# A change to a kernel

A Trainium2 kernel in raw Bass. Each change is traced through the code before it is run; then its result is given, and at the end why.

## The inputs

The reference program's inputs, by name, type and shape:

~~~text
x: float32 [16, 128, 256]
ctx_1024: float32 [16, 128, 128]
fside_BxSx2_0: float32 [16, 128, 2]
L0_xattn_Wq: float32 [256, 256]
L0_xattn_Wkv: float32 [128, 512]
L0_xattn_Wout: float32 [256, 256]
L0_xattn_bout: float32 [256]
L0_ffn_gate_w: float32 [32, 256]
L0_ffn_w_gate_up: float32 [32, 256, 352]
L0_ffn_w_down: float32 [32, 176, 256]
L0_ffn_ws_gate_up: float32 [256, 704]
L0_ffn_ws_down: float32 [352, 256]
~~~

## The kernel

This version passes the check below. Parts that the changes do not touch are left out, as marked.

~~~python
from contextlib import ExitStack
import numpy as np
import concourse.bass as bass
from concourse import mybir
ALU = mybir.AluOpType
ACT = mybir.ActivationFunctionType
AX = mybir.AxisListType
F32 = mybir.dt.float32
F16 = mybir.dt.float16
U32 = mybir.dt.uint32
P = 128
NB, D, DC = 16, 256, 128
NH, HD = 32, 8
QUADS, SLOT = NH // 4, 32
DK = D // P
MAXROW = 3 * HD
SCALE = float(1.0 / np.sqrt(np.float32(HD)))
EPS = 1e-5
TWO_PI = 6.283185
BIG = 12582912.0
NE, INNER, TOPK, CAP = 32, 176, 6, 48
GROUPS, TOPG = 8, 3
SHARED = 2 * INNER
ROUTE_SCALE = 16.0
HALF, LOT = NE // 2, 4
IH = INNER // 2
T = NB * P
COUNT_ACT = 4
class Batch:
    def __init__(self, half, par):
        self.half, self.par = half + par // 2, par % 2
        self.n = 2 * self.half + self.par
    def __add__(self, k):
        return Batch(self.half, self.par + k) if k >= 0 or self.par + k >= 0 else Batch(self.half - 1, self.par + k + 2)
def at_least(eng, sem, count):
    if not isinstance(count, int) or count > 0:
        eng.wait_ge(sem, count)
def build(nc, x, ctx_in, pos, wq, wkv, wout, bout, gate_w, w_gu, w_dn, ws_gu, ws_dn, out):
    with ExitStack() as es:
        def keep(name, shape, dt=F32):
            return es.enter_context(nc.sbuf_tensor(name, shape, dt))
        def sem(name):
            return es.enter_context(nc.semaphore(name))
        X = keep("X", [P, NB, D])
# ... lines 45 to 49 left out
class Ring:
    def __init__(self, nc, keep, sem, w_gu, w_dn):
# ... lines 52 to 55 left out
        self.w_dn = w_dn.rearrange("e (p m) n -> p e m n", m=2)
    def load(self, eng, half, lot):
        a, e = lot * LOT, half * HALF + lot * LOT
        for k in range(LOT):
            eng.dma_start(self.gu[:, a + k, :, :], self.w_gu[:, e + k]).then_inc(self.lot_in[lot], 16)
        eng.dma_start(self.dn[:, a:a + LOT, :, :], self.w_dn[:, e:e + LOT]).then_inc(self.lot_in[lot], 16)
    LOADS = 16 * 5
def attention(nc, sem, X, identf, st2, ring, x, ctx_in, pos, wq, wkv, wout, bout):
    with ExitStack() as es:
        def sb(name, shape, dt=F32):
            return es.enter_context(nc.sbuf_tensor(name, shape, dt))
        POS = sb("POS", [P, NB, 2])
        WQ = sb("WQ", [P, DK, D])
        WKV = sb("WKV", [P, 2 * D])
        WO = sb("WO", [P, DK, D])
        BO = sb("BO", [P, D])
        identh = sb("identh", [P, P], F16)
        CT = [sb(f"CT{i}", [P, DC]) for i in range(2)]
        xn = sb("xn", [P, D])
        xcT = [sb(f"xcT{i}", [P, 3, P]) for i in range(2)]
        t1 = sb("t1", [P, 2 * D])
        t2 = sb("t2", [P, 2 * D])
        rot = sb("rot", [P, 2 * D])
        tokst = sb("tokst", [P, 2, NH, SLOT], F16)
        qst = [sb(f"qst{i}", [P, QUADS, P], F16) for i in range(2)]
        kT = sb("kT", [P, QUADS, P], F16)
        kz = [sb(f"kz{i}", [P, 4, QUADS, P], F16) for i in range(2)]
        V = [sb(f"V{i}", [P, NH, SLOT]) for i in range(2)]
        mx = [sb(f"mx{i}", [P, 2, 4], F16) for i in range(2)]
        mxs = [sb(f"mxs{i}", [8, P], F16) for i in range(2)]
        pw = [sb(f"pw{i}", [P, 4 * P]) for i in range(2)]
        OT = [sb(f"OT{i}", [P, 4, P]) for i in range(2)]
        rec = sb("rec", [P, 2, NH // 2])
        attn = sb("attn", [P, D])
        attnT = sb("attnT", [P, DK, P])
# ... lines 91 to 96 left out
        RC = sb("RC", [P, NB, 4, 2])
        RS = sb("RS", [P, NB, 4, 2])
        bank = [es.enter_context(nc.psum_tensor(f"bank{i}", [P, 512], F32)) for i in range(8)]
        SB, STB, OB, M0, M1 = bank[0:2], bank[2:4], bank[4:6], bank[6], bank[7]
        x_in = [sem(f"x_in{i}") for i in range(4)]
        pos_in, w_in, bo_in = sem("pos_in"), sem("w_in"), sem("bo_in")
        ctx_in_s = [sem(f"ctx_in{i}") for i in range(2)]
        consts, consts2 = sem("consts"), sem("consts2")
        stat1, mv1_ok, std1, rs1_ok = sem("stat1"), sem("mv1_ok"), sem("std1"), sem("rs1_ok")
        turn_s, sin_s, rope_tab = sem("turn_s"), sem("sin_s"), sem("rope_tab")
        xn_ok, x_biased = sem("xn_ok"), sem("x_biased")
        xcT_mm, xcT_ok = sem("xcT_mm"), sem("xcT_ok")
        qk_mm, rope_ok, rot_ok, hi_ok, tokst_ok = sem("qk_mm"), sem("rope_ok"), sem("rot_ok"), sem("hi_ok"), sem("tokst_ok")
        qstT_mm, kstT_mm, qst_ok, kT_ok = sem("qstT_mm"), sem("kstT_mm"), sem("qst_ok"), sem("kT_ok")
        kz_in = [sem(f"kz_in{i}") for i in range(2)]
        v_mm, v_ok = sem("v_mm"), sem("v_ok")
        s_mm, max_ok, mxT_mm, mxs_ok = sem("s_mm"), sem("max_ok"), sem("mxT_mm"), sem("mxs_ok")
        mr_in = [sem(f"mr_in{i}") for i in range(2)]
        st_mm, exp_ok, pv_mm, OT_ok = sem("st_mm"), sem("exp_ok"), sem("pv_mm"), sem("OT_ok")
        ob_mm, rec_ok, attn_ok = sem("ob_mm"), sem("rec_ok"), sem("attn_ok")
        attnT_mm, attnT_ok, wo_mm, x1_ok, st2_ok = (sem(n) for n in ("attnT_mm", "attnT_ok", "wo_mm", "x1_ok", "st2_ok"))
        xr = x.rearrange("b p d -> p b d")
        def periods(eng, period):
            period(Batch(-1, 1))
            period(Batch(0, 0))
            period(Batch(0, 1))
            with eng.Fori(0, 6) as i:
                for u in range(2):
                    period(Batch(i, 2 + u))
            for n in (14, 15, 16):
                period(Batch(n // 2, n % 2))
        def inside(b, lo=0, hi=NB - 1):
            return not isinstance(b.n, int) or lo <= b.n <= hi
        block = es.enter_context(nc.Block())
        @block.sync
        def _(sp):
            sp.dma_start(POS[:, :, :], pos.rearrange("b p a -> p b a")).then_inc(pos_in, 16)
            for c in range(4):
                sp.dma_start(X[:, 4 * c:4 * c + 4, :], xr[:, 4 * c:4 * c + 4, :]).then_inc(x_in[c], 16)
                if c == 0:
                    sp.dma_start(CT[0][:, :], ctx_in[0]).then_inc(ctx_in_s[0], 16)
                    sp.dma_start(WQ[:, :, :], wq.rearrange("(c p) n -> p c n", p=P)).then_inc(w_in, 16)
                    sp.dma_start(WKV[:, :], wkv).then_inc(w_in, 16)
                    sp.dma_start(WO[:, :, :], wout.rearrange("(c p) n -> p c n", p=P)).then_inc(w_in, 16)
                    sp.dma_start(BO[:, :], bout.rearrange("(a n) -> a n", a=1).broadcast_to([P, D])).then_inc(bo_in, 16)
            sp.wait_ge(consts, 8)
            def period(b):
                m2 = b + 2
                if inside(m2):
                    at_least(sp, xcT_mm, b.n + 1)
                    sp.wait_ge(consts, 8)
                    sp.dma_start(CT[m2.par][:, :], ctx_in[m2.n]).then_inc(ctx_in_s[m2.par], 16)
                m1 = b + 1
                if inside(m1):
                    at_least(sp, kT_ok, m1.n + 1)
                    for j in range(4):
                        sp.dma_start(kz[m1.par][32 * j:32 * j + 32, j, :, :],
                                     kT[32 * j:32 * j + 32, :, :]).then_inc(kz_in[m1.par], 16)
                for g in (1, 3, 5, 7):
                    who, half = (b, (g + 3) // 2) if g < 5 else (m1, (g - 5) // 2)
                    if inside(who):
                        k = 4 * who.n + half
                        sp.wait_ge(mxs_ok, k + 1)
                        dst = qst[who.par][MAXROW:P:SLOT, 2 * half:2 * half + 2, :]
                        for q in range(2):
                            sp.dma_start(dst[:, q, :], mxs[half % 2][4 * q:4 * q + 4, :]).then_inc(mr_in[half % 2], 16)
            periods(sp, period)
        @block.gpsimd
        def _(pool):
            pool.memset(identf[:, :], 0.0).then_inc(consts, 1)
            pool.memset(identh[:, :], 0.0).then_inc(consts, 1)
            for i in range(2):
                pool.memset(kz[i][:, :, :, :], 0.0).then_inc(consts, 1)
                pool.memset(V[i][:, :, HD + 1:SLOT], 0.0).then_inc(consts, 1)
                pool.memset(V[i][:, :, HD:HD + 1], 1.0).then_inc(consts, 1)
            pool.wait_ge(consts, 2)
            for m in (identf, identh):
                pool.affine_select(out=m[:, :], in_=m[:, :], compare_op=ALU.not_equal, fill=1.0, base=0,
                                   pattern=[[-1, P]], channel_multiplier=1).then_inc(consts2, 1)
            pool.memset(tokst[:, :, :, MAXROW:SLOT], 0.0).then_inc(consts2, 1)
            pool.wait_ge(consts2, 3)
            pool.memset(tokst[:, 1, :, MAXROW:MAXROW + 1], 1.0).then_inc(consts2, 1)
            def split(m):
                at_least(pool, rope_ok, m.n + 1)
                at_least(pool, tokst_ok, 2 * m.n)
                pool.tensor_tensor(rot[:, :], t1[:, :], t2[:, :], ALU.add).then_inc(rot_ok, 1)
                pool.wait_ge(consts2, 4)
                at_least(pool, rot_ok, m.n + 1)
                at_least(pool, kstT_mm, m.n)
                r4 = rot[:, :].rearrange("p (w h d) -> p w h d", w=2, d=HD)
                pool.tensor_copy(tokst[:, :, :, 0:HD], r4).then_inc(hi_ok, 1)
                at_least(pool, hi_ok, m.n + 1)
                pool.wait_ge(consts2, 4)
                hi = tokst[:, :, :, 0:HD]
                for w in range(2):
                    a = (2 - w) * HD
                    pool.tensor_tensor(tokst[:, w, :, a:a + HD], r4[:, w], hi[:, w], ALU.subtract)
                    a = (1 + w) * HD
                    ins = pool.tensor_copy(tokst[:, w, :, a:a + HD], hi[:, w])
                    ins.then_inc(tokst_ok, 1)
            def add_bias(m):
                at_least(pool, xn_ok, m.n + 1)
                pool.tensor_tensor(X[:, m.n, :], X[:, m.n, :], BO[:, :], ALU.add).then_inc(x_biased, 1)
            pool.wait_ge(bo_in, 16)
            add_bias(Batch(0, 0))
            split(Batch(0, 0))
            def period(b):
                if inside(b + 2):
                    add_bias(b + 2)
                    split(b + 2)
            periods(pool, period)
        @block.scalar
        def _(act):
            for lot in range(HALF // LOT):
                ring.load(act, 0, lot)
            act.wait_ge(turn_s, 5)
            act.activation(ang[:, :, :, :, :], turns[:, :, :, :, :], ACT.Sin, scale=TWO_PI).then_inc(sin_s, 1)
            act.wait_ge(mv1_ok, 2)
            act.activation(rs1[:, :, 0], nb1[:, :, 0], ACT.Sqrt).then_inc(std1, 1)
            def norm(m):
                act.wait_ge(rs1_ok, 2)
                at_least(act, xcT_mm, m.n)
                act.activation(xn[:, :], X[:, m.n, :], ACT.Identity, bias=nb1[:, m.n, :],
                               scale=rs1[:, m.n, :]).then_inc(xn_ok, 1)
            def evac_xcT(m):
                at_least(act, xcT_mm, m.n + 1)
                at_least(act, v_mm, m.n - 1)
                act.copy(xcT[m.par][:, :, :], M1[:, 0:3 * P].rearrange("p (c t) -> p c t", c=3)).then_inc(xcT_ok, 1)
            norm(Batch(0, 0))
            evac_xcT(Batch(0, 0))
            def period(b):
                m1, m2, o = b + 1, b + 2, b + -1
                for g in range(QUADS):
                    if inside(b):
                        act.wait_ge(st_mm, QUADS * b.n + g + 1)
                        at_least(act, pv_mm, QUADS * b.n + g - 1)
                        act.activation(pw[g % 2][:, :], STB[g % 2][:, :], ACT.Exp, scale=SCALE).then_inc(exp_ok, 1)
                    if g == 0 and inside(m1):
                        at_least(act, qstT_mm, m1.n + 1)
                        at_least(act, st_mm, QUADS * b.n)
                        act.copy(qst[m1.par][:, :, :], M0[:, :].bitcast(F16).rearrange("p (q t) -> p q t", q=QUADS)).then_inc(qst_ok, 1)
                    if g == 1:
                        if inside(m1):
                            at_least(act, kstT_mm, m1.n + 1)
                            if inside(b):
                                act.wait_ge(kz_in[b.par], 64 * (b.half + 1))
                            act.copy(kT[:, :, :], M1[:, :].bitcast(F16).rearrange("p (q t) -> p q t", q=QUADS)).then_inc(kT_ok, 1)
                        if inside(m2):
                            norm(m2)
                        if inside(o):
                            evac_OT(o, 1)
                    if g == 3 and inside(m2):
                        evac_xcT(m2)
                    if g == 4 and inside(m1):
                        at_least(act, v_mm, m1.n + 1)
                        at_least(act, pv_mm, QUADS * b.n)
                        act.copy(V[m1.par][:, :, 0:HD], M0[:, 0:D].rearrange("p (h d) -> p h d", d=HD)).then_inc(v_ok, 1)
                    if g == 5 and inside(b):
                        evac_OT(b, 0)
                    if g == 6 and inside(o):
                        act.wait_ge(attnT_mm, o.n + 1)
                        at_least(act, wo_mm, o.n)
                        act.copy(attnT[:, :, :], M0[:, D:2 * D].rearrange("p (c t) -> p c t", c=DK)).then_inc(attnT_ok, 1)
            def evac_OT(m, half):
                act.wait_ge(pv_mm, QUADS * m.n + 4 * half + 4)
                at_least(act, ob_mm, 2 * m.n + half - 1)
                act.copy(OT[half][:, :, :], OB[half][:, :].rearrange("p (q t) -> p q t", q=4)).then_inc(OT_ok, 1)
            periods(act, period)
        @block.vector
        def _(dve):
# ... lines 267 to 272 left out
            dve.wait_ge(turn_s, 4)
            dve.tensor_scalar(ang[:, :, :, :, :], turns[:, :, :, :, :], BIG, BIG, ALU.add, ALU.subtract).then_inc(rope_tab, 1)
            dve.wait_ge(rope_tab, 1)
            dve.tensor_tensor(turns[:, :, :, :, :], turns[:, :, :, :, :], ang[:, :, :, :, :], ALU.subtract).then_inc(turn_s, 1)
            for c in range(4):
                dve.wait_ge(x_in[c], 16)
# ... lines 279 to 289 left out
            for r in range(2):
                dve.tensor_copy(RC[:, :, :, r], cos)
                dve.tensor_scalar(RS[:, :, :, r], sin, -1.0 if r == 0 else 1.0, None, ALU.mult).then_inc(rope_tab, 1)
            dve.wait_ge(std1, 1)
            dve.reciprocal(rs1[:, :, 0], rs1[:, :, 0]).then_inc(rs1_ok, 1)
# ... lines 295 to 297 left out
            dve.wait_ge(rope_tab, 3)
            def rope(m):
                at_least(dve, qk_mm, m.n + 1)
                at_least(dve, rot_ok, m.n)
                qk = M1[:, :].rearrange("p (x a r) -> p x a r", a=4, r=2)
                o1 = t1[:, :].rearrange("p (x a) -> p x a", a=8)
                o2 = t2[:, :].rearrange("p (x a r) -> p x a r", a=4, r=2)
                rc = RC[:, m.n].rearrange("p a r -> p (a r)").unsqueeze(1).broadcast_to([P, 2 * NH, 8])
                dve.tensor_tensor(o1, M1[:, :].rearrange("p (x a) -> p x a", a=8), rc, ALU.mult)
                for r in range(2):
                    rs = RS[:, m.n, :, r].unsqueeze(1).broadcast_to([P, 2 * NH, 4])
                    ins = dve.tensor_tensor(o2[:, :, :, r], qk[:, :, :, 1 - r], rs, ALU.mult)
                ins.then_inc(rope_ok, 1)
            rope(Batch(0, 0))
            def row_max(m, u):
                dve.wait_ge(s_mm, QUADS * m.n + u + 1)
                if not (isinstance(m.n, int) and 4 * m.n + u // 2 < 2):
                    dve.wait_ge(mxT_mm, 4 * m.n + u // 2 - 1)
                dve.tensor_reduce(mx[u // 2 % 2][:, u % 2, :], SB[u % 2][:, :].rearrange("p (j t) -> p j t", j=4),
                                  axis=AX.X, op=ALU.max, negate=True).then_inc(max_ok, 1)
            def evac_max(m, half):
                k = 4 * m.n + half
                dve.wait_ge(mxT_mm, k + 1)
                at_least(dve, mr_in[half % 2], 32 * (2 * m.n + half // 2))
                dve.tensor_copy(mxs[half % 2][:, :], SB[1][0:8, 0:P // 2].bitcast(F16)).then_inc(mxs_ok, 1)
            def normalise(m, half):
                at_least(dve, ob_mm, 2 * m.n + half + 1)
                ob = OB[half][:, :].rearrange("p (h s) -> p h s", s=SLOT)
                at_least(dve, attn_ok, 2 * m.n + half)
                dve.reciprocal(rec[:, half, :], ob[:, :, HD]).then_inc(rec_ok, 1)
                at_least(dve, attnT_mm, m.n)
                dve.wait_ge(rec_ok, 2 * m.n + half + 1)
                dve.tensor_tensor(attn[:, half * P:half * P + P].rearrange("p (h d) -> p h d", d=HD), ob[:, :, 0:HD],
                                  rec[:, half, :].unsqueeze(2).broadcast_to([P, NH // 2, HD]), ALU.mult).then_inc(attn_ok, 1)
            def period(b):
                m1, m2, o = b + 1, b + 2, b + -1
                for g in range(QUADS):
                    who, u = (b, g + 5) if g < 3 else (m1, g - 3)
                    if inside(who):
                        row_max(who, u)
                    if g % 2 == 1:
                        who, half = (b, (g + 3) // 2) if g < 5 else (m1, (g - 5) // 2)
                        if inside(who):
                            evac_max(who, half)
                    if g == 0 and inside(o):
                        normalise(o, 0)
                    if g == 3 and inside(o):
                        normalise(o, 1)
                    if g == 5 and inside(m2):
                        rope(m2)
                    if g == 7 and inside(o):
                        dve.wait_ge(wo_mm, o.n + 1)
                        dve.wait_ge(x_biased, o.n + 1)
                        dve.tensor_tensor(X[:, o.n, :], M0[:, 0:D], X[:, o.n, :], ALU.add).then_inc(x1_ok, 1)
                        dve.wait_ge(x1_ok, o.n + 1)
                        dve.wait_ge(rope_tab, 3)
                        dve.bn_stats(st2[:, o.n, :], X[:, o.n, :]).then_inc(st2_ok, 1)
            periods(dve, period)
        @block.tensor
        def _(pe):
            pe.wait_ge(consts2, 4)
            pe.wait_ge(consts, 8)
            def transpose_xc(m):
                at_least(pe, xn_ok, m.n + 1)
                pe.wait_ge(ctx_in_s[m.par], 16 * (m.half + 1))
                at_least(pe, kT_ok, m.n - 1)
                for c in range(DK):
                    pe.transpose(M1[:, c * P:c * P + P], xn[:, c * P:c * P + P], identf[:, :])
                pe.transpose(M1[:, DK * P:DK * P + P], CT[m.par][:, :], identf[:, :]).then_inc(xcT_mm, 1)
            def project_qk(m):
                at_least(pe, xcT_ok, m.n + 1)
                for c in range(DK):
                    pe.matmul(M1[:, 0:D], xcT[m.par][:, c, :], WQ[:, c, :], start=(c == 0), stop=(c == DK - 1))
                pe.matmul(M1[:, D:2 * D], xcT[m.par][:, DK, :], WKV[:, 0:D], start=True, stop=True).then_inc(qk_mm, 1)
            def transpose_stacks(m):
                at_least(pe, tokst_ok, 2 * m.n + 2)
                at_least(pe, v_ok, m.n)
                at_least(pe, x1_ok, m.n - 2)
                for q in range(QUADS):
                    ins = pe.transpose(M0[:, q * 64:q * 64 + 64].bitcast(F16), tokst[:, 0, 4 * q:4 * q + 4, :], identh[:, :])
                ins.then_inc(qstT_mm, 1)
                at_least(pe, rope_ok, m.n + 1)
                for q in range(QUADS):
                    ins = pe.transpose(M1[:, q * 64:q * 64 + 64].bitcast(F16), tokst[:, 1, 4 * q:4 * q + 4, :], identh[:, :])
                ins.then_inc(kstT_mm, 1)
            def project_v(m):
                at_least(pe, qst_ok, m.n + 1)
                pe.matmul(M0[:, 0:D], xcT[m.par][:, DK, :], WKV[:, D:2 * D], start=True, stop=True).then_inc(v_mm, 1)
            def logits_q(m, u):
                if u == 0:
                    at_least(pe, qst_ok, m.n + 1)
                    pe.wait_ge(kz_in[m.par], 64 * (m.half + 1))
                at_least(pe, max_ok, QUADS * m.n + u - 1)
                if u % 2:
                    at_least(pe, mxs_ok, 4 * m.n + u // 2)
                pe.matmul(SB[u % 2][:, :], qst[m.par][:, u, :], kz[m.par][:, :, u, :], start=True, stop=True).then_inc(s_mm, 1)
            def transpose_max(m, half):
                pe.wait_ge(max_ok, QUADS * m.n + 2 * half + 2)
                pe.transpose(SB[1][0:8, 0:P // 2].bitcast(F16), mx[half % 2][:, :, :], identh[:, :]).then_inc(mxT_mm, 1)
            def logits_k(m, g):
                at_least(pe, exp_ok, QUADS * m.n + g - 1)
                if g % 2 == 0:
                    half = g // 2
                    pe.wait_ge(mr_in[half % 2], 32 * (2 * m.n + half // 2 + 1))
                for j in range(4):
                    ins = pe.matmul(STB[g % 2][:, j * P:j * P + P], kz[m.par][:, j, g, :], qst[m.par][:, g, :],
                                    start=True, stop=True)
                ins.then_inc(st_mm, 1)
            def weigh_values(m, g):
                pe.wait_ge(exp_ok, QUADS * m.n + g + 1)
                if g == 0:
                    at_least(pe, v_ok, m.n + 1)
                if g % 4 == 0:
                    at_least(pe, attn_ok, 2 * m.n + g // 4 - 1)
                for j in range(4):
                    ins = pe.matmul(OB[g // 4][32 * j:32 * j + 32, (g % 4) * P:(g % 4) * P + P], V[m.par][:, 4 * g + j, :],
                                    pw[g % 2][:, j * P:j * P + P], start=True, stop=True, tile_position=(0, 32 * j))
                ins.then_inc(pv_mm, 1)
            def transpose_outputs(m, half):
                pe.wait_ge(OT_ok, 2 * m.n + half + 1)
                for q in range(4):
                    ins = pe.transpose(OB[half][:, q * P:q * P + P], OT[half][:, q, :], identf[:, :])
                ins.then_inc(ob_mm, 1)
            def transpose_attn(m):
                pe.wait_ge(attn_ok, 2 * m.n + 2)
                pe.wait_ge(v_ok, min(m.n + 3, NB) if isinstance(m.n, int) else m.n + 3)
                for c in range(DK):
                    ins = pe.transpose(M0[:, D + c * P:D + c * P + P], attn[:, c * P:c * P + P], identf[:, :])
                ins.then_inc(attnT_mm, 1)
            def project_out(m):
                pe.wait_ge(attnT_ok, m.n + 1)
                for c in range(DK):
                    ins = pe.matmul(M0[:, 0:D], attnT[:, c, :], WO[:, c, :], start=(c == 0), stop=(c == DK - 1))
                ins.then_inc(wo_mm, 1)
            pe.wait_ge(w_in, 48)
            transpose_xc(Batch(0, 0))
            project_qk(Batch(0, 0))
            def period(b):
                m1, m2, o = b + 1, b + 2, b + -1
                for g in range(QUADS):
                    if inside(b):
                        logits_k(b, g)
                    who, u = (b, g + 5) if g < 3 else (m1, g - 3)
                    if inside(who):
                        logits_q(who, u)
                    if g % 2 == 1:
                        who, half = (b, (g + 3) // 2) if g < 5 else (m1, (g - 5) // 2)
                        if inside(who):
                            transpose_max(who, half)
                    if g == 0 and inside(o):
                        weigh_values(o, QUADS - 1)
                    if g > 0 and inside(b):
                        weigh_values(b, g - 1)
                    if g == 0 and inside(m1):
                        transpose_stacks(m1)
                    if g == 2:
                        if inside(m2):
                            transpose_xc(m2)
                        if inside(o):
                            transpose_outputs(o, 1)
                    if g == 3 and inside(m1):
                        project_v(m1)
                    if g == 4 and inside(m2):
                        project_qk(m2)
                    if g == 5 and inside(o):
                        transpose_attn(o)
                    if g == 7:
                        if inside(o):
                            project_out(o)
                        if inside(b):
                            transpose_outputs(b, 0)
            periods(pe, period)
def mixture(nc, sem, X, identf, st2, ring, gate_w, ws_gu, ws_dn, out):
    G4, R = 4, CAP // 4
    FC = [(0, 128), (128, 128), (256, SHARED - 256)]
    ROW = D + NE
    with ExitStack() as es:
        def sb(name, shape, dt=F32):
            return es.enter_context(nc.sbuf_tensor(name, shape, dt))
        table = nc.dram_tensor("table", (T, ROW), F32, kind="Internal").ap()
# ... lines 478 to 484 left out
        WSG = sb("WSG", [P, DK, 2 * SHARED])
        WSD = sb("WSD", [P, 3, D])
# ... lines 487 to 522 left out
        dst = sb("dst", [CAP, NE], U32)
# ... lines 524 to 530 left out
        bank = [es.enter_context(nc.psum_tensor(f"mbank{i}", [P, 512], F32)) for i in range(8)]
        GU, DN, TB, LG = bank[0:4], bank[4], bank[5:7], bank[7]
        EB, YB = bank[0:3], bank[3:5]
# ... lines 534 to 548 left out
        def _(sp):
            sp.dma_start(gw[:, :], gate_w).then_inc(gw_in, 16)
            sp.dma_start(WSG[:, :, :], ws_gu.rearrange("(c p) f -> p c f", p=P)).then_inc(w2_in, 16)
            sp.dma_start(WSD[:, 0:2, :], ws_dn[0:256].rearrange("(c p) n -> p c n", p=P)).then_inc(w2_in, 16)
            sp.dma_start(WSD[0:FC[2][1], 2, :], ws_dn[256:SHARED]).then_inc(w2_in, 16)
            sp.wait_ge(zero_ok, 1)
            sp.dma_start(out[T:T + CAP, :], zero[:, :]).then_inc(zero_in, 16)
            for m in range(NB):
                sp.wait_ge(h_ok, m + 1)
                sp.dma_start(table[m * P:m * P + P, 0:D], h[m % 2][:, :]).then_inc(h_in[m % 2], 16)
            for m in range(NB):
                if m == 4:
                    sp.wait_ge(wt_ok, 1)
                    sp.dma_start(table[:, D:ROW].rearrange("(b p) e -> p b e", p=P), wt[:, :, :]).then_inc(wt_in, 16)
                sp.wait_ge(ro_ok, m + 1)
                sp.dma_start(out[m * P:m * P + P, :], ro[m % 2][:, :]).then_inc(ro_in[m % 2], 16)
            for lot in range(HALF // LOT):
                sp.wait_ge(y_mm, LOT * (lot + 1))
                ring.load(sp, 1, lot)
        @block.gpsimd
        def _(pool):
            pool.memset(zero[:, :], 0.0).then_inc(zero_ok, 1)
            pool.memset(tri[:, :], 1.0).then_inc(mc_ok, 1)
            pool.memset(ones4[:, :], 1.0).then_inc(mc2_ok, 1)
            pool.wait_ge(mc_ok, 1)
            pool.affine_select(out=tri[:, 0:P], in_=tri[:, 0:P], compare_op=ALU.is_ge, fill=0.0, base=0,
                               pattern=[[1, P]], channel_multiplier=-1).then_inc(mc2_ok, 1)
            pool.iota(io8[:, :], [[1, GROUPS]], base=0, channel_multiplier=0, allow_small_or_imprecise_dtypes=True).then_inc(mc2_ok, 1)
            pool.iota(io32[:, :], [[1, NE]], base=0, channel_multiplier=0, allow_small_or_imprecise_dtypes=True).then_inc(mc2_ok, 1)
            pool.iota(io48[:, :], [[1, CAP]], base=0, channel_multiplier=0, allow_small_or_imprecise_dtypes=True).then_inc(mc2_ok, 1)
            pool.iota(pcol[:, :], [[0, 1]], base=0, channel_multiplier=1, allow_small_or_imprecise_dtypes=True).then_inc(mc2_ok, 1)
            for g in range(G4):
                rows = slice(NE * g, NE * g + NE)
                pool.wait_ge(mc2_ok, 6 + 2 * g)
                pool.iota(thr[rows, :], [[1, R]], base=R * g, channel_multiplier=0, allow_small_or_imprecise_dtypes=True).then_inc(mc2_ok, 1)
                pool.iota(own[rows, :], [[1, NE]], base=0, channel_multiplier=-1, allow_small_or_imprecise_dtypes=True).then_inc(mc2_ok, 1)
            for r in range(R):
                if r == 0:
                    pool.wait_ge(toki_ok, 1)
                    for i in range(2):
                        pool.wait_ge(h_in[i], 16 * (NB // 2))
                    pool.wait_ge(wt_in, 16)
                pool.indirect_dma_start(xg[:, r, :], None, table[:, :], bass.IndirectOffsetOnAxis(ap=toki[:, r:r + 1], axis=0)
                                        ).then_inc(xg_in[r], 16)
            pool.wait_ge(zero_in, 16)
            for i in range(2):
                pool.wait_ge(ro_in[i], 16 * (NB // 2))
            def add(e, s):
                pool.wait_ge(ys_ok, e + 1)
                pool.wait_ge(ix_ok, e + 1)
                at_least(pool, add_in, 16 * e)
                pool.indirect_dma_start(out[:, :], bass.IndirectOffsetOnAxis(ap=ix[s % 3][:, 0:1], axis=0), ys[s % 3][:, :], None,
                                        compute_op=ALU.add).then_inc(add_in, 16)
            for e in range(NE):
                add(e, e)
            pool.wait_ge(add_in, 16 * NE)
        @block.scalar
        def _(act):
            act.wait_ge(mv2_ok, 2)
            act.activation(rs2[:, :], nb2[:, :], ACT.Sqrt).then_inc(std2, 1)
            act.wait_ge(gwT_mm, 1)
            act.copy(gwT[:, :, :], TB[0][:, 0:DK * NE].rearrange("p (c e) -> p c e", c=DK)).then_inc(gwT_ok, 1)
            act.wait_ge(rs2_ok, 2)
            for m in range(NB):
                at_least(act, hT_mm, m - 1)
                at_least(act, h_in[m % 2], 16 * (m // 2))
                act.activation(h[m % 2][:, :], X[:, m, :], ACT.Identity, bias=nb2[:, m:m + 1],
                               scale=rs2[:, m:m + 1]).then_inc(h_ok, 1)
            def gate(k, f):
                c, n = 3 * k + f, FC[f][1]
                act.wait_ge(up_mm, c + 1)
                at_least(act, ac_ok, c - 1)
                act.activation(sg[c % 2][0:n, :], GU[2 * (c % 2)][0:n, :], ACT.Silu).then_inc(sg_ok, 1)
            for f in range(3):
                gate(0, f)
            act.wait_ge(sc_ok, 1)
            act.activation(ex[:, :, :], sc[:, :, :], ACT.Exp).then_inc(ex_ok, 1)
            for k in range(1, 4):
                for f in range(3):
                    gate(k, f)
                if k == 2:
                    act.wait_ge(cum_ok, 4)
                    act.wait_ge(cnt_ok, 1)
                    for r in range(R - COUNT_ACT, R):
                        if r > R - COUNT_ACT:
                            act.wait_ge(cnt_act, r - (R - COUNT_ACT))
                        act.activation(junk2[:, :], cum[:, :], ACT.Sign, bias=thr_half[:, r:r + 1], scale=-1.0,
                                       accum_out=tok[:, r:r + 1]).then_inc(cnt_act, 1)
            for r in range(R):
                act.wait_ge(xb_mm, r + 1)
                for c in range(DK):
                    ins = act.copy(xbT[:, c, :, :].rearrange("p e (g r) -> p r g e", g=G4)[:, r],
                                   TB[r % 2][:, c * P:c * P + P].rearrange("p (g e) -> p g e", g=G4))
                ins.then_inc(xb_ok, 1)
            for e in range(NE):
                act.wait_ge(eup_mm, e + 1)
                at_least(act, ea_ok, e - 1)
                act.activation(es_[e % 2][:, :, :], EB[e % 3][0:IH, 0:2 * CAP].rearrange("p (m q) -> p m q", m=2), ACT.Silu).then_inc(es_ok, 1)
        @block.vector
        def _(dve):
            done = [0]
            def step(ins):
                done[0] += 1
                ins.then_inc(route, 1)
                dve.wait_ge(route, done[0])
# ... lines 654 to 666 left out
            def gated(k, f):
                c, n = 3 * k + f, FC[f][1]
                dve.wait_ge(sg_ok, c + 1)
                at_least(dve, dn_mm, 4 * (k - 1))
                dve.tensor_tensor(ac[k % 2][0:n, f, :], GU[2 * (c % 2) + 1][0:n, :], sg[c % 2][0:n, :], ALU.mult).then_inc(ac_ok, 1)
            def residual(m):
                dve.wait_ge(dn_mm, m + 1)
                at_least(dve, ro_in[m % 2], 16 * (m // 2))
                dve.tensor_tensor(ro[m % 2][:, :], DN[:, 0:D], X[:, m, :], ALU.add).then_inc(ro_ok, 1)
# ... lines 676 to 695 left out
            step(dve.tensor_reduce(smx[:, :], sc[:, :, :], axis=AX.X, op=ALU.max))
            dve.tensor_tensor(sc[:, :, :], sc[:, :, :], smx[:, :].unsqueeze(2).broadcast_to([P, NB, NE]), ALU.subtract).then_inc(sc_ok, 1)
            gated(0, 1)
            gated(0, 2)
# ... lines 700 to 735 left out
            def count(r):
                step(dve.tensor_scalar(junk[:, :], cum[:, :], thr[:, r:r + 1], None, ALU.is_le, ALU.add,
                                       accum_out=tok[:, r:r + 1]))
# ... lines 739 to 744 left out
            step(dve.tensor_scalar(tok[:, n:R], tok[:, n:R], 0.5, T / 2, ALU.mult, ALU.add))
            dve.tensor_scalar(toki[:, :], tok[:, :], float(T - 1), None, ALU.min).then_inc(toki_ok, 1)
            own_r = own[:, :].unsqueeze(1).broadcast_to([P, R, NE])
            dve.tensor_tensor(tw[:, :, 0, :], own_r, tok[:, :].unsqueeze(2).broadcast_to([P, R, NE]), ALU.mult)
# ... lines 749 to 760 left out
            step(dve.tensor_scalar(inv[:, :], tw48[:, 0, :], float(T), pcol[:, :], ALU.is_ge, ALU.mult))
            dve.tensor_tensor(dst[:, :], inv[:, :], tw48[:, 0, :], ALU.add).then_inc(dst_ok, 1)
            dve.wait_ge(dst_ok, 1)
            def weighted(e):
                dve.wait_ge(y_mm, e + 1)
                at_least(dve, add_in, 16 * (e - 2))
                dve.tensor_copy(ix[e % 3][:, :], dst[:, e:e + 1]).then_inc(ix_ok, 1)
                dve.tensor_scalar(ys[e % 3][:, :], YB[e % 2][0:CAP, 0:D], tw48[:, 1, e:e + 1], None, ALU.mult).then_inc(ys_ok, 1)
            for e in range(NE):
# ... lines 770 to 783 left out
            def logits(m):
                pe.wait_ge(hT_ok, m + 1)
                for c in range(DK):
                    ins = pe.matmul(LG[:, m * NE:m * NE + NE], hT[:, c, m * P:m * P + P], gwT[:, c, :], start=(c == 0), stop=(c == DK - 1))
                ins.then_inc(lg_mm, 1)
# ... lines 789 to 876 left out
_INS = ["x", "ctx_1024", "fside_BxSx2_0", "L0_xattn_Wq", "L0_xattn_Wkv", "L0_xattn_Wout", "L0_xattn_bout",
        "L0_ffn_gate_w", "L0_ffn_w_gate_up", "L0_ffn_w_down", "L0_ffn_ws_gate_up", "L0_ffn_ws_down"]
def kernel(**inputs):
# ... lines 880 to 883 left out
    for name in _INS:
        a = np.ascontiguousarray(inputs[name])
        arrays[f"in_{name}"] = a
        args.append(nc.dram_tensor(f"in_{name}", a.shape, F32, kind="ExternalInput").ap())
    out = nc.dram_tensor("out", (T + CAP, D), F32, kind="ExternalOutput").ap()
# ... lines 889 to 892 left out
~~~

## The check

Each version is built for the chip and then run in the instruction-level simulator with its race detector on. The run must end, and the outputs must be finite and agree with the reference within bounds. A version can fail by a data race, a semaphore race, a deadlock, NaN or inf, wrong values, a read of memory that it has not written, or a refusal by the build. The simulator fills memory that was never written with NaN and refuses most reads of bytes that still belong to an earlier tile.

## Change 1, to the kernel above

~~~diff
--- before.py
+++ after.py
@@ -76,12 +76,12 @@
         t1 = sb("t1", [P, 2 * D])
         t2 = sb("t2", [P, 2 * D])
         rot = sb("rot", [P, 2 * D])
-        tokst = sb("tokst", [P, 2, NH, SLOT], F16)
+        tokst = [sb(f"tokst{i}", [P, 2, NH, SLOT], F16) for i in range(2)]
         qst = [sb(f"qst{i}", [P, QUADS, P], F16) for i in range(2)]
         kT = sb("kT", [P, QUADS, P], F16)
         kz = [sb(f"kz{i}", [P, 4, QUADS, P], F16) for i in range(2)]
         V = [sb(f"V{i}", [P, NH, SLOT]) for i in range(2)]
-        mx = [sb(f"mx{i}", [P, 2, 4], F16) for i in range(2)]
+        mx = [sb(f"mx{i}", [P, 4, 2], F16) for i in range(2)]
         mxs = [sb(f"mxs{i}", [8, P], F16) for i in range(2)]
         pw = [sb(f"pw{i}", [P, 4 * P]) for i in range(2)]
         OT = [sb(f"OT{i}", [P, 4, P]) for i in range(2)]
@@ -117,13 +117,12 @@
         attnT_mm, attnT_ok, wo_mm, x1_ok, st2_ok = (sem(n) for n in ("attnT_mm", "attnT_ok", "wo_mm", "x1_ok", "st2_ok"))
         xr = x.rearrange("b p d -> p b d")
         def periods(eng, period):
-            period(Batch(-1, 1))
-            period(Batch(0, 0))
-            period(Batch(0, 1))
-            with eng.Fori(0, 6) as i:
+            for n in range(-3, 2):
+                period(Batch(n // 2, n % 2))
+            with eng.Fori(0, 5) as i:
                 for u in range(2):
                     period(Batch(i, 2 + u))
-            for n in (14, 15, 16):
+            for n in range(12, NB + 1):
                 period(Batch(n // 2, n % 2))
         def inside(b, lo=0, hi=NB - 1):
             return not isinstance(b.n, int) or lo <= b.n <= hi
@@ -141,25 +140,23 @@
                     sp.dma_start(BO[:, :], bout.rearrange("(a n) -> a n", a=1).broadcast_to([P, D])).then_inc(bo_in, 16)
             sp.wait_ge(consts, 8)
             def period(b):
-                m2 = b + 2
-                if inside(m2):
-                    at_least(sp, xcT_mm, b.n + 1)
-                    sp.wait_ge(consts, 8)
-                    sp.dma_start(CT[m2.par][:, :], ctx_in[m2.n]).then_inc(ctx_in_s[m2.par], 16)
-                m1 = b + 1
+                m1, m3 = b + 1, b + 3
                 if inside(m1):
-                    at_least(sp, kT_ok, m1.n + 1)
+                    at_least(sp, v_ok, m1.n + 1)
                     for j in range(4):
                         sp.dma_start(kz[m1.par][32 * j:32 * j + 32, j, :, :],
                                      kT[32 * j:32 * j + 32, :, :]).then_inc(kz_in[m1.par], 16)
+                if inside(m3) and not (isinstance(m3.n, int) and m3.n < 1):
+                    at_least(sp, xcT_mm, m3.n - 1)
+                    sp.wait_ge(consts, 8)
+                    sp.dma_start(CT[m3.par][:, :], ctx_in[m3.n]).then_inc(ctx_in_s[m3.par], 16)
                 for g in (1, 3, 5, 7):
                     who, half = (b, (g + 3) // 2) if g < 5 else (m1, (g - 5) // 2)
                     if inside(who):
                         k = 4 * who.n + half
                         sp.wait_ge(mxs_ok, k + 1)
-                        dst = qst[who.par][MAXROW:P:SLOT, 2 * half:2 * half + 2, :]
-                        for q in range(2):
-                            sp.dma_start(dst[:, q, :], mxs[half % 2][4 * q:4 * q + 4, :]).then_inc(mr_in[half % 2], 16)
+                        sp.dma_start(qst[who.par][MAXROW:P:SLOT, 2 * half:2 * half + 2, :],
+                                     mxs[half % 2][:, :].rearrange("(j q) t -> j q t", q=2)).then_inc(mr_in[half % 2], 16)
             periods(sp, period)
         @block.gpsimd
         def _(pool):
@@ -173,37 +170,37 @@
             for m in (identf, identh):
                 pool.affine_select(out=m[:, :], in_=m[:, :], compare_op=ALU.not_equal, fill=1.0, base=0,
                                    pattern=[[-1, P]], channel_multiplier=1).then_inc(consts2, 1)
-            pool.memset(tokst[:, :, :, MAXROW:SLOT], 0.0).then_inc(consts2, 1)
-            pool.wait_ge(consts2, 3)
-            pool.memset(tokst[:, 1, :, MAXROW:MAXROW + 1], 1.0).then_inc(consts2, 1)
+            for i in range(2):
+                pool.memset(tokst[i][:, :, :, MAXROW:SLOT], 0.0).then_inc(consts2, 1)
+            pool.wait_ge(consts2, 4)
+            for i in range(2):
+                pool.memset(tokst[i][:, 1, :, MAXROW:MAXROW + 1], 1.0).then_inc(consts2, 1)
             def split(m):
                 at_least(pool, rope_ok, m.n + 1)
                 at_least(pool, tokst_ok, 2 * m.n)
                 pool.tensor_tensor(rot[:, :], t1[:, :], t2[:, :], ALU.add).then_inc(rot_ok, 1)
-                pool.wait_ge(consts2, 4)
+                pool.wait_ge(consts2, 6)
                 at_least(pool, rot_ok, m.n + 1)
-                at_least(pool, kstT_mm, m.n)
+                at_least(pool, qstT_mm, m.n - 1)
+                ts = tokst[m.par]
                 r4 = rot[:, :].rearrange("p (w h d) -> p w h d", w=2, d=HD)
-                pool.tensor_copy(tokst[:, :, :, 0:HD], r4).then_inc(hi_ok, 1)
+                pool.tensor_copy(ts[:, :, :, 0:HD], r4).then_inc(hi_ok, 1)
+                pool.wait_ge(consts2, 6)
                 at_least(pool, hi_ok, m.n + 1)
-                pool.wait_ge(consts2, 4)
-                hi = tokst[:, :, :, 0:HD]
+                hi = ts[:, :, :, 0:HD]
                 for w in range(2):
                     a = (2 - w) * HD
-                    pool.tensor_tensor(tokst[:, w, :, a:a + HD], r4[:, w], hi[:, w], ALU.subtract)
+                    pool.tensor_tensor(ts[:, w, :, a:a + HD], r4[:, w], hi[:, w], ALU.subtract)
                     a = (1 + w) * HD
-                    ins = pool.tensor_copy(tokst[:, w, :, a:a + HD], hi[:, w])
-                    ins.then_inc(tokst_ok, 1)
+                    pool.tensor_copy(ts[:, w, :, a:a + HD], hi[:, w]).then_inc(tokst_ok, 1)
             def add_bias(m):
                 at_least(pool, xn_ok, m.n + 1)
                 pool.tensor_tensor(X[:, m.n, :], X[:, m.n, :], BO[:, :], ALU.add).then_inc(x_biased, 1)
             pool.wait_ge(bo_in, 16)
-            add_bias(Batch(0, 0))
-            split(Batch(0, 0))
             def period(b):
-                if inside(b + 2):
-                    add_bias(b + 2)
-                    split(b + 2)
+                if inside(b + 3):
+                    add_bias(b + 3)
+                    split(b + 3)
             periods(pool, period)
         @block.scalar
         def _(act):
@@ -223,40 +220,39 @@
                 at_least(act, v_mm, m.n - 1)
                 act.copy(xcT[m.par][:, :, :], M1[:, 0:3 * P].rearrange("p (c t) -> p c t", c=3)).then_inc(xcT_ok, 1)
             norm(Batch(0, 0))
-            evac_xcT(Batch(0, 0))
             def period(b):
-                m1, m2, o = b + 1, b + 2, b + -1
+                m1, m2, m3, m4, o = b + 1, b + 2, b + 3, b + 4, b + -1
                 for g in range(QUADS):
                     if inside(b):
                         act.wait_ge(st_mm, QUADS * b.n + g + 1)
                         at_least(act, pv_mm, QUADS * b.n + g - 1)
                         act.activation(pw[g % 2][:, :], STB[g % 2][:, :], ACT.Exp, scale=SCALE).then_inc(exp_ok, 1)
                     if g == 0 and inside(m1):
-                        at_least(act, qstT_mm, m1.n + 1)
-                        at_least(act, st_mm, QUADS * b.n)
-                        act.copy(qst[m1.par][:, :, :], M0[:, :].bitcast(F16).rearrange("p (q t) -> p q t", q=QUADS)).then_inc(qst_ok, 1)
-                    if g == 1:
-                        if inside(m1):
-                            at_least(act, kstT_mm, m1.n + 1)
-                            if inside(b):
-                                act.wait_ge(kz_in[b.par], 64 * (b.half + 1))
-                            act.copy(kT[:, :, :], M1[:, :].bitcast(F16).rearrange("p (q t) -> p q t", q=QUADS)).then_inc(kT_ok, 1)
-                        if inside(m2):
-                            norm(m2)
-                        if inside(o):
-                            evac_OT(o, 1)
-                    if g == 3 and inside(m2):
-                        evac_xcT(m2)
-                    if g == 4 and inside(m1):
                         at_least(act, v_mm, m1.n + 1)
                         at_least(act, pv_mm, QUADS * b.n)
                         act.copy(V[m1.par][:, :, 0:HD], M0[:, 0:D].rearrange("p (h d) -> p h d", d=HD)).then_inc(v_ok, 1)
+                    if g == 1:
+                        if inside(m1):
+                            at_least(act, qstT_mm, m1.n + 1)
+                            at_least(act, st_mm, QUADS * b.n)
+                            act.copy(qst[m1.par][:, :, :], M0[:, :].bitcast(F16).rearrange("p (q t) -> p q t", q=QUADS)).then_inc(qst_ok, 1)
+                        if inside(m3):
+                            evac_xcT(m3)
+                    if g == 2 and inside(o):
+                        evac_OT(o, 1)
+                    if g == 3 and inside(m4):
+                        norm(m4)
                     if g == 5 and inside(b):
                         evac_OT(b, 0)
-                    if g == 6 and inside(o):
+                    if g == 5 and inside(o):
                         act.wait_ge(attnT_mm, o.n + 1)
                         at_least(act, wo_mm, o.n)
                         act.copy(attnT[:, :, :], M0[:, D:2 * D].rearrange("p (c t) -> p c t", c=DK)).then_inc(attnT_ok, 1)
+                    if g == 6 and inside(m2):
+                        at_least(act, kstT_mm, m2.n + 1)
+                        if inside(m1):
+                            act.wait_ge(kz_in[m1.par], 64 * (m1.half + 1))
+                        act.copy(kT[:, :, :], M1[:, :].bitcast(F16).rearrange("p (q t) -> p q t", q=QUADS)).then_inc(kT_ok, 1)
             def evac_OT(m, half):
                 act.wait_ge(pv_mm, QUADS * m.n + 4 * half + 4)
                 at_least(act, ob_mm, 2 * m.n + half - 1)
@@ -308,17 +304,16 @@
                     rs = RS[:, m.n, :, r].unsqueeze(1).broadcast_to([P, 2 * NH, 4])
                     ins = dve.tensor_tensor(o2[:, :, :, r], qk[:, :, :, 1 - r], rs, ALU.mult)
                 ins.then_inc(rope_ok, 1)
-            rope(Batch(0, 0))
             def row_max(m, u):
                 dve.wait_ge(s_mm, QUADS * m.n + u + 1)
                 if not (isinstance(m.n, int) and 4 * m.n + u // 2 < 2):
                     dve.wait_ge(mxT_mm, 4 * m.n + u // 2 - 1)
-                dve.tensor_reduce(mx[u // 2 % 2][:, u % 2, :], SB[u % 2][:, :].rearrange("p (j t) -> p j t", j=4),
+                dve.tensor_reduce(mx[u // 2 % 2][:, :, u % 2], SB[u % 2][:, :].rearrange("p (j t) -> p j t", j=4),
                                   axis=AX.X, op=ALU.max, negate=True).then_inc(max_ok, 1)
             def evac_max(m, half):
                 k = 4 * m.n + half
                 dve.wait_ge(mxT_mm, k + 1)
-                at_least(dve, mr_in[half % 2], 32 * (2 * m.n + half // 2))
+                at_least(dve, mr_in[half % 2], 16 * (2 * m.n + half // 2))
                 dve.tensor_copy(mxs[half % 2][:, :], SB[1][0:8, 0:P // 2].bitcast(F16)).then_inc(mxs_ok, 1)
             def normalise(m, half):
                 at_least(dve, ob_mm, 2 * m.n + half + 1)
@@ -330,7 +325,7 @@
                 dve.tensor_tensor(attn[:, half * P:half * P + P].rearrange("p (h d) -> p h d", d=HD), ob[:, :, 0:HD],
                                   rec[:, half, :].unsqueeze(2).broadcast_to([P, NH // 2, HD]), ALU.mult).then_inc(attn_ok, 1)
             def period(b):
-                m1, m2, o = b + 1, b + 2, b + -1
+                m1, m3, o = b + 1, b + 3, b + -1
                 for g in range(QUADS):
                     who, u = (b, g + 5) if g < 3 else (m1, g - 3)
                     if inside(who):
@@ -343,8 +338,8 @@
                         normalise(o, 0)
                     if g == 3 and inside(o):
                         normalise(o, 1)
-                    if g == 5 and inside(m2):
-                        rope(m2)
+                    if g == 3 and inside(m3):
+                        rope(m3)
                     if g == 7 and inside(o):
                         dve.wait_ge(wo_mm, o.n + 1)
                         dve.wait_ge(x_biased, o.n + 1)
@@ -355,7 +350,7 @@
             periods(dve, period)
         @block.tensor
         def _(pe):
-            pe.wait_ge(consts2, 4)
+            pe.wait_ge(consts2, 6)
             pe.wait_ge(consts, 8)
             def transpose_xc(m):
                 at_least(pe, xn_ok, m.n + 1)
@@ -369,19 +364,19 @@
                 for c in range(DK):
                     pe.matmul(M1[:, 0:D], xcT[m.par][:, c, :], WQ[:, c, :], start=(c == 0), stop=(c == DK - 1))
                 pe.matmul(M1[:, D:2 * D], xcT[m.par][:, DK, :], WKV[:, 0:D], start=True, stop=True).then_inc(qk_mm, 1)
-            def transpose_stacks(m):
+            def transpose_q(m):
+                at_least(pe, v_ok, m.n + 1)
+                for q in range(QUADS):
+                    ins = pe.transpose(M0[:, q * 64:q * 64 + 64].bitcast(F16), tokst[m.par][:, 0, 4 * q:4 * q + 4, :], identh[:, :])
+                ins.then_inc(qstT_mm, 1)
+            def transpose_k(m):
                 at_least(pe, tokst_ok, 2 * m.n + 2)
-                at_least(pe, v_ok, m.n)
-                at_least(pe, x1_ok, m.n - 2)
+                at_least(pe, rope_ok, min(m.n + 2, NB) if isinstance(m.n, int) else m.n + 2)
                 for q in range(QUADS):
-                    ins = pe.transpose(M0[:, q * 64:q * 64 + 64].bitcast(F16), tokst[:, 0, 4 * q:4 * q + 4, :], identh[:, :])
-                ins.then_inc(qstT_mm, 1)
-                at_least(pe, rope_ok, m.n + 1)
-                for q in range(QUADS):
-                    ins = pe.transpose(M1[:, q * 64:q * 64 + 64].bitcast(F16), tokst[:, 1, 4 * q:4 * q + 4, :], identh[:, :])
+                    ins = pe.transpose(M1[:, q * 64:q * 64 + 64].bitcast(F16), tokst[m.par][:, 1, 4 * q:4 * q + 4, :], identh[:, :])
                 ins.then_inc(kstT_mm, 1)
             def project_v(m):
-                at_least(pe, qst_ok, m.n + 1)
+                at_least(pe, x1_ok, m.n - 2)
                 pe.matmul(M0[:, 0:D], xcT[m.par][:, DK, :], WKV[:, D:2 * D], start=True, stop=True).then_inc(v_mm, 1)
             def logits_q(m, u):
                 if u == 0:
@@ -398,7 +393,7 @@
                 at_least(pe, exp_ok, QUADS * m.n + g - 1)
                 if g % 2 == 0:
                     half = g // 2
-                    pe.wait_ge(mr_in[half % 2], 32 * (2 * m.n + half // 2 + 1))
+                    pe.wait_ge(mr_in[half % 2], 16 * (2 * m.n + half // 2 + 1))
                 for j in range(4):
                     ins = pe.matmul(STB[g % 2][:, j * P:j * P + P], kz[m.par][:, j, g, :], qst[m.par][:, g, :],
                                     start=True, stop=True)
@@ -420,7 +415,7 @@
                 ins.then_inc(ob_mm, 1)
             def transpose_attn(m):
                 pe.wait_ge(attn_ok, 2 * m.n + 2)
-                pe.wait_ge(v_ok, min(m.n + 3, NB) if isinstance(m.n, int) else m.n + 3)
+                pe.wait_ge(qst_ok, min(m.n + 3, NB) if isinstance(m.n, int) else m.n + 3)
                 for c in range(DK):
                     ins = pe.transpose(M0[:, D + c * P:D + c * P + P], attn[:, c * P:c * P + P], identf[:, :])
                 ins.then_inc(attnT_mm, 1)
@@ -430,10 +425,8 @@
                     ins = pe.matmul(M0[:, 0:D], attnT[:, c, :], WO[:, c, :], start=(c == 0), stop=(c == DK - 1))
                 ins.then_inc(wo_mm, 1)
             pe.wait_ge(w_in, 48)
-            transpose_xc(Batch(0, 0))
-            project_qk(Batch(0, 0))
             def period(b):
-                m1, m2, o = b + 1, b + 2, b + -1
+                m1, m2, m3, o = b + 1, b + 2, b + 3, b + -1
                 for g in range(QUADS):
                     if inside(b):
                         logits_k(b, g)
@@ -444,28 +437,29 @@
                         who, half = (b, (g + 3) // 2) if g < 5 else (m1, (g - 5) // 2)
                         if inside(who):
                             transpose_max(who, half)
+                    if g == 0 and inside(m1):
+                        project_v(m1)
                     if g == 0 and inside(o):
                         weigh_values(o, QUADS - 1)
                     if g > 0 and inside(b):
                         weigh_values(b, g - 1)
-                    if g == 0 and inside(m1):
-                        transpose_stacks(m1)
+                    if g == 0 and inside(m3):
+                        transpose_xc(m3)
+                    if g == 1 and inside(m1):
+                        transpose_q(m1)
                     if g == 2:
-                        if inside(m2):
-                            transpose_xc(m2)
-                        if inside(o):
-                            transpose_outputs(o, 1)
-                    if g == 3 and inside(m1):
-                        project_v(m1)
-                    if g == 4 and inside(m2):
-                        project_qk(m2)
-                    if g == 5 and inside(o):
+                        if inside(m3):
+                            project_qk(m3)
+                    if g == 3 and inside(o):
+                        transpose_outputs(o, 1)
+                    if g == 4 and inside(o):
                         transpose_attn(o)
-                    if g == 7:
-                        if inside(o):
-                            project_out(o)
-                        if inside(b):
-                            transpose_outputs(b, 0)
+                    if g == 5 and inside(m2):
+                        transpose_k(m2)
+                    if g == 6 and inside(o):
+                        project_out(o)
+                    if g == 7 and inside(b):
+                        transpose_outputs(b, 0)
             periods(pe, period)
 def mixture(nc, sem, X, identf, st2, ring, gate_w, ws_gu, ws_dn, out):
     G4, R = 4, CAP // 4
~~~

### Trace

**Step 1. The diff by hunk.**
- Buffers: `tokst` becomes two; `mx` becomes `[P, 4, 2]`.
- `periods`: python n = -3..1, Fori over n = 2..11, python n = 12..16.
- SP: kz DMAs wait `v_ok`; CT load moves to b+3; one max-row DMA with 16 per `mr_in`.
- Pool: `consts2` reaches 6; `split` waits `qstT_mm`; add_bias/split run at b+3; prologue removed.
- ACT: V copy g0, qst copy and evac_xcT(m3) g1, evac_OT(o,1) g2, norm(m4) g3, attnT g5, kT(m2) g6; prologue `evac_xcT` removed.
- DVE: prologue `rope` removed; rope(m3) at g3; max output and `mr_in` counts changed.
- PE: `transpose_stacks` split into `transpose_q` and `transpose_k`; `project_v` waits `x1_ok`; `transpose_attn` waits `qst_ok`; prologue removed; period reordered.

**Step 2. Loop bounds.** Fori(0,5) with `Batch(i, 2 + u)` gives n = 2i+2+u, from 2 to 11. There `m4` reaches 15 and `o` starts at 1, so the always-true `inside` for symbolic batches is harmless. At n = -3, `b + 3` is batch 0 and `b + 4` is batch 1. ACT issues norm(0) before the periods, then norm(1) at b = -3: order kept.

**Step 3. tokst slots.** split(m) overwrites the slot of m-2 after `at_least(pool, qstT_mm, m.n - 1)`, so transpose_q(m-2) has completed. transpose_k(m-2) was issued a period earlier on PE, whose matmuls complete in program order. `transpose_q` has lost its `tokst_ok` wait, but transpose_k(m), one period earlier, holds `at_least(pe, tokst_ok, 2 * m.n + 2)`. The constants count 2 + 2 + 2 = 6, matching both waits. The slots are ordered.

**Step 4. kT and kz.** For b = 4, SP waits `v_ok` ≥ 6. ACT issues kT(5) at b = 3 g6 and V(5) at b = 4 g0; ACT is a strict FIFO, and as one increment after several instructions serves elsewhere here (`xb_ok`), the later increment covers the kT copy. kz[1] was last read by logits_k(3,7); ACT's exp at g0 waits `st_mm` ≥ 33 first. The next kT write waits `kz_in[m1.par]` for all four DMAs. This chain closes.

**Step 5. M0.** In period b: project_v(b+1) waits `x1_ok` ≥ b-1, the add for b-2. V copy, then transpose_q after `v_ok` ≥ b+2. qst copy, then transpose_attn(b-1) after `qst_ok` ≥ b+2. project_out follows `attnT_ok`. At b = 15 the `min` gives 16, and 16 increments exist. M0 has one user at a time.

**Step 6. CT, xn, xcT.** CT for m3 waits `xcT_mm` ≥ m3-1, so transpose_xc(m3-2) has read its slot. norm(m4) waits `xcT_mm` ≥ m4. evac_xcT(m3) waits `v_mm` ≥ m3-1, which is project_v(m3-2) at g0 of the same PE period, ahead of transpose_xc. No read is overtaken.

**Step 7. M1, middle trip.** At b = 4, transpose_xc(7) waits `kT_ok` ≥ 6, the kT(5) copy issued at b = 3. That copy waited `kstT_mm` ≥ 6, and transpose_k(5) waited `rope_ok` ≥ 7, so rope(6) has finished reading M1. Then project_qk(7) waits `xcT_ok` ≥ 8, and transpose_k(6) waits `rope_ok` ≥ 8. Steady state is ordered.

**Step 8. M1, first trips.** Does that chain exist for batch 1?
- b = -3 on PE: transpose_xc(0) at g0, project_qk(0) at g2 into `M1[:, 0:2*D]`, `qk_mm` = 1. `m2` is -1, so no transpose_k.
- b = -3 on DVE: rope(0) at g3 waits `qk_mm` ≥ 1 and reads all of M1 in three instructions; `rope_ok` = 1 afterwards.
- b = -2 on PE: g0 has m1 = -1, so transpose_xc(1) is PE's next work. It writes `M1[:, 0:384]`.

Its waits are `xn_ok` ≥ 2, `ctx_in_s[1]` ≥ 16 and `at_least(pe, kT_ok, 0)`, which emits nothing. `xn_ok` = 2 comes from norm(1), ACT b = -3 g3, which needs `rs1_ok` ≥ 2, `xcT_mm` ≥ 1 and ACT's earlier evac_xcT(0). `rs1_ok` is raised before DVE reaches rope. CT[1]'s load waits only `consts`, as `at_least(sp, xcT_mm, 0)` is empty. None of these follows rope(0).

The old code had transpose_stacks(0) before transpose_xc(1), with `at_least(pe, rope_ok, m.n + 1)`; now transpose_k(0) is at g5 of b = -2, after transpose_xc(1) and project_qk(1). So PE may overwrite M1 while DVE reads it: an unordered write and read of the same bytes in one bank. The Trainium skill's PSUM page says a TensorE write and a VectorE read on one bank and quadrant at once raise a collision.

**Step 9. Batch 2.** At b = -1, transpose_xc(2) waits `kT_ok` ≥ 1, behind transpose_k(0), which waits `rope_ok` ≥ 2. The gap is batch 1's alone.

**Step 10. OB and deadlock.** weigh_values(b,4) waits `attn_ok` ≥ 2b, from normalise(o,1) at DVE g3, fed by transpose_outputs(o,1) at PE g3 and evac_OT(o,1) at ACT g2. PE g5 transpose_k(m2) needs rope(m3) at DVE g3, fed by project_qk(m3) at PE g2. The kT copy at ACT g6 needs only PE g5 and the kz DMAs. Every wait looks back, so no cycle appears.

**Step 11. Max-row DMA.** `mx` is now (j, q), so row 2j+q of `mxs` goes to partition 24+32j, slot 2·half+q; logically right, and 16 per `mr_in` matches both waits. The source `"(j q) t -> j q t"`, however, steps one partition in its second dimension. The Trainium skill's DMA page says such an SBUF-side pattern builds and mis-addresses on the chip, running on in the same partition. Whether the simulator follows it is not stated. If it does, q = 1 reads bytes beyond `mxs`, but only from period -1 onwards.

**Step 12. Weighing.** The missing order between rope(0) and transpose_xc(1) on M1 rests on printed lines alone, holds on any schedule as an absent edge, and is met in period -2. The DMA pattern comes later and depends on the simulator's addressing. A race report on M1 (bank7) is the forecast.

Verdict before the run: it fails with a data race (chance of passing: 5 in 100).

### Result

The version was refused by the build.

~~~text
AssertionError: Cannot rearrange SBTensorHandle or PSumTensorHandle across different partitions
  line 130, in attention: @block.sync
  line 160, in _: periods(sp, period)
  line 121, in periods: period(Batch(n // 2, n % 2))
  line 159, in period: mxs[half % 2][:, :].rearrange("(j q) t -> j q t", q=2)).then_inc(mr_in[half % 2], 16)
~~~

## Trying a fix

Step 11 found line 159's `"(j q) t -> j q t"` stepping partitions in a second dimension; the build refuses it. One DMA per `q`, reading `mxs` rows `q:8:2`, keeps `mx`'s layout; `mr_in` counts return to 32. Step 8's missing `rope(0)` order on M1 is mended by `rope_ok`.

~~~diff
--- before.py
+++ after.py
@@ -156,6 +156,7 @@
                         k = 4 * who.n + half
                         sp.wait_ge(mxs_ok, k + 1)
-                        sp.dma_start(qst[who.par][MAXROW:P:SLOT, 2 * half:2 * half + 2, :],
-                                     mxs[half % 2][:, :].rearrange("(j q) t -> j q t", q=2)).then_inc(mr_in[half % 2], 16)
+                        dst = qst[who.par][MAXROW:P:SLOT, 2 * half:2 * half + 2, :]
+                        for q in range(2):
+                            sp.dma_start(dst[:, q, :], mxs[half % 2][q:8:2, :]).then_inc(mr_in[half % 2], 16)
             periods(sp, period)
         @block.gpsimd
@@ -314,5 +315,5 @@
                 k = 4 * m.n + half
                 dve.wait_ge(mxT_mm, k + 1)
-                at_least(dve, mr_in[half % 2], 16 * (2 * m.n + half // 2))
+                at_least(dve, mr_in[half % 2], 32 * (2 * m.n + half // 2))
                 dve.tensor_copy(mxs[half % 2][:, :], SB[1][0:8, 0:P // 2].bitcast(F16)).then_inc(mxs_ok, 1)
             def normalise(m, half):
@@ -357,4 +358,5 @@
                 pe.wait_ge(ctx_in_s[m.par], 16 * (m.half + 1))
                 at_least(pe, kT_ok, m.n - 1)
+                at_least(pe, rope_ok, m.n)
                 for c in range(DK):
                     pe.transpose(M1[:, c * P:c * P + P], xn[:, c * P:c * P + P], identf[:, :])
@@ -394,5 +396,5 @@
                 if g % 2 == 0:
                     half = g // 2
-                    pe.wait_ge(mr_in[half % 2], 16 * (2 * m.n + half // 2 + 1))
+                    pe.wait_ge(mr_in[half % 2], 32 * (2 * m.n + half // 2 + 1))
                 for j in range(4):
                     ins = pe.matmul(STB[g % 2][:, j * P:j * P + P], kz[m.par][:, j, g, :], qst[m.par][:, g, :],
~~~

Each source now has its partitions in dim 0 alone, four rows 2j+q against partitions 24+32j, and two DMAs give the 32 that both waits count. The `rope_ok` wait looks one period back, so `transpose_xc(1)` follows `rope(0)` without a cycle. The remaining risks are the step-2 partition slice, SBUF space for the second `tokst`, and a hidden race in the reordered periods; a pass is more likely than not. Chance of passing: 77 in 100.

The patched version passed the check.

The run confirms that the patched version builds and passes; it was not run on a chip. The strided row slices cure the refused view. They give up the change's single max-row DMA per half, and with it the `mr_in` count of 16. Passing `mxs[half % 2][:, :]` whole, if the builder pairs its 8 rows with the 4 by 2 destination, would be another place to mend. No run tested the `rope_ok` line alone.

## Why change 1 failed

The deciding rule comes from the message: the builder does not let `rearrange` move an `SBTensorHandle` or `PSumTensorHandle` across partitions. It depends on no semaphore or schedule. Before the change, each DMA took one contiguous slice of `mxs` rows, so the partition dimension stayed first and whole.

The skill's DMA page says that an SBUF-side pattern whose non-leading dimension steps whole partitions builds and mis-addresses. For this `rearrange` the builder stops first.

The order on `M1` has its own rule: a write by one engine to a bank and quadrant that another engine has read must be ordered after the last read, here by a wait. `transpose_stacks(0)` gave it before the change, through its `rope_ok` wait ahead of `transpose_xc(1)`.

On a chip. The build refuses this version, so no program exists and nothing reaches a chip.

The trace in hindsight. Step 11 reached the right expression and property, but took from the DMA page that such a pattern builds. It never asked whether `rearrange` itself accepts the split, so step 12 ranked the place by period and by simulator addressing. A refusal by the build precedes any race report.

The printed code gave a warning. The old lines reached the same destination with `mxs[half % 2][4 * q:4 * q + 4, :]`, one slice of partitions per DMA. The other printed on-chip rearranges keep `p` whole and in front, while groupings such as `"(c p) n -> p c n"` are applied to DRAM inputs.

The second fault, in step 8, stands in the printed lines, but the failing version was never built, so no run could report it. In the patched version `at_least(pe, rope_ok, m.n)` in `transpose_xc` asks for `rope_ok` ≥ 1 at batch 1.

To carry over. When a change to a raw Bass kernel merges several partition-sliced DMAs into one, check whether the new view of the `SBTensorHandle` splits or moves its partition dimension through `rearrange`; the builder refuses that before any ordering fault can be met.
